# A change to a kernel

A Trainium2 kernel in raw Bass. Each change is traced through the code before it is run; then its result is given, and at the end why.

## The inputs

From the reference program:

~~~python
kernel_name = 'mk_gnn_resnorm_d4_gnn_r8_d2a9d0'
~~~

The reference program's inputs, by name, type and shape:

~~~text
x: float32 [512, 512]
src: int32 [16384]
dst: int32 [16384]
edge_weight: float32 [16384]
L0_gnn_Wqkv: float32 [1536, 512]
L0_gnn_bqkv: float32 [1536]
L0_gnn_Wo: float32 [512, 512]
L0_gnn_bo: float32 [512]
L0_gnn_W1: float32 [512, 512]
L0_gnn_b1: float32 [512]
L0_gnn_g1: float32 [512]
L0_gnn_beta1: float32 [512]
L0_gnn_g2: float32 [512]
L0_gnn_beta2: float32 [512]
L1_gnn_wc: float32 [512, 512]
L1_gnn_wn: float32 [512, 512]
L1_gnn_bias: float32 [512]
L2_gnn_Wq: float32 [512, 512]
L2_gnn_bq: float32 [512]
L2_gnn_Wk: float32 [512, 512]
L2_gnn_bk: float32 [512]
L2_gnn_Wv: float32 [512, 512]
L2_gnn_bv: float32 [512]
L2_gnn_Wo: float32 [512, 512]
L2_gnn_bo: float32 [512]
L2_gnn_W1: float32 [512, 1024]
L2_gnn_b1: float32 [1024]
L2_gnn_W2: float32 [1024, 512]
L2_gnn_b2: float32 [512]
L2_gnn_g1: float32 [512]
L2_gnn_be1: float32 [512]
L2_gnn_g2: float32 [512]
L2_gnn_be2: float32 [512]
L3_gnn_W: float32 [512, 1024]
L3_gnn_b: float32 [512]
~~~

## The kernel

This version passes the check below. Parts that the changes do not touch are left out, as marked.

~~~python
import concourse.bass as bass
from concourse import mybir
from contextlib import ExitStack
FP32 = mybir.dt.float32
BF16 = mybir.dt.bfloat16
FP16 = mybir.dt.float16
I32 = mybir.dt.int32
ALU = mybir.AluOpType
ACT = mybir.ActivationFunctionType
AX = mybir.AxisListType
P = 128
N = 512
D = 512
NB = N // P
H = 8
HD = D // H
E_ = 16384
NT = E_ // P
NG = NT // 2
WIN = 32
NWIN = N // WIN
GI = 4
NI = NG // GI
NEG = -1000000000.0
EPS = 1e-05
SCALE = HD ** -0.5
R = 4
NU = 2 * NB
UN = N // 2
UNIT_HEADS = [0, 2, 4, 6, 1, 3, 5, 7]
def ring_order():
    order = []
    def add(stage, index, engine):
        order.append(((stage,) + tuple(index), engine))
    for b in range(NB):
        add("QT", (b,), "A")
    for b in range(NB):
        add("KT", (b,), "A")
    for b in range(NB):
        add("V", (b,), "A")
    for h in range(H):
        for b in range(NB):
            add("S", (h, b), "A")
    for b in range(NB):
        add("BD", (b,), "D")
    for b in range(NB):
        add("AD", (b,), "A")
    for h in range(H):
        for b in range(NB):
            add("PT", (h, b), "AD"[b % 2])
    for b in range(NB):
        add("OT", (b,), "A")
    for b in range(NB):
        add("WO", (b,), "D")
    for b in range(NB + 1):
        if b < NB:
            add("HT", (b,), "A")
        if b:
            add("W1", (b - 1,), "D")
    for b in range(NB + 1):
        if b < NB:
            add("X1T", (b,), "A")
        if b:
            add("BETA", (b - 1,), "A")
            add("ALPHA", (b - 1,), "D")
    for b in range(NB):
        add("SUM", (b,), "D")
    for b in range(NB):
        add("X2T", (b,), "A")
    for b in range(NB):
        add("KT2", (b,), "A")
    for b in range(NB):
        add("QT2", (b,), "A")
    for b in range(NB):
        add("V2", (b,), "D")
    for u in range(NU):
        for p in range(H // 2):
            add("ST", (u, p), "A")
    for b in range(NB):
        add("OT2", (b,), "A")
    for b in range(NB):
        add("WO2", (b,), "D")
    for b in range(NB):
        add("HT2", (b,), "A")
    for f in range(2 * NB):
        add("FT", (f,), "A")
    for b in range(NB):
        add("FF", (b,), "D")
    for b in range(NB + 1):
        if b < NB:
            add("X3T", (b,), "A")
        if b:
            add("Z1", (b - 1,), "D")
    for b in range(NB):
        add("NST", (b,), "A")
    for b in range(NB):
        add("Z2", (b,), "D")
    return order
ORDER = ring_order()
POS = {name: k for k, (name, _) in enumerate(ORDER)}
EMPTIED = {}
for _k, (_name, _engine) in enumerate(ORDER):
    EMPTIED[_name] = (_engine, 1 + sum(e == _engine for _, e in ORDER[:_k]))
VECTORS_0 = ["bv0", "bo0", "b10", "g10", "be10", "g20", "be20"]
VECTORS_2 = ["bv2", "bo2", "b22", "g12", "be12", "g22", "be22"]
def gnn_program(nc, a, out):
    ctx = ExitStack()
    with ctx:
        def sb(name, shape, dt=FP32):
            return ctx.enter_context(nc.sbuf_tensor(name, shape, dt))
        def sem(name):
            return ctx.enter_context(nc.semaphore(name))
        key_dram = nc.dram_tensor("key_scratch", [NT, P], FP32, kind="Internal").ap()
        X = sb("X", [P, NB, D])
        HH = sb("HH", [P, NB, D])
        RB = sb("RB", [P, NB, D])
        QB = sb("QB", [P, NB, N])
        KB = sb("KB", [P, NB, N])
        VB = sb("VB", [P, NB, D])
        WAF = sb("WAF", [P, 4 * NB * D + 2 * GI * 2 * WIN])
        WA = WAF[:, 0:4 * NB * D].rearrange("p (w b n) -> p w b n", w=4, b=NB)
        XT = WA[:, 3, :, :]
        rhs = WAF[:, :].bitcast(BF16).rearrange("p (t k n) -> p t k n", t=NT + 2 * GI, k=4)
        WB = sb("WB", [P, NB, D])
        WC = sb("WC", [P, NB, D])
        A_SD = sb("A_SD", [P, NB, N])
        W_SD = sb("W_SD", [P, NB, N])
        G = sb("G", [P, E_])
        probs = G[:, :].rearrange("p (k n) -> p k n", n=N)
        wqkv2 = G[:, 0:6144].rearrange("p (w k n) -> p w k n", w=3, k=NB)
        wcn = G[:, 8192:12288].rearrange("p (w k n) -> p w k n", w=2, k=NB)
        w22 = G[:, 12288:16384].rearrange("p (k n) -> p k n", k=2 * NB)
        sT = G[:, 0:8192].rearrange("p (s h n) -> p s h n", s=4, h=H)
        max_tree = G[:, 8192:9216].rearrange("p (h n) -> p h n", h=4)
        sum_tree = G[:, 9216:11264].rearrange("p (s h n) -> p s h n", s=2, h=4)
        share = G[:, 11264:11520]
        NADJ = G[:, 11520:12032].rearrange("p (s n) -> p s n", s=2)
        FT = G[:, 0:4096].rearrange("p (f n) -> p f n", f=2 * NB)
        A_DS = WA[:, 0, :, :]
        B_DS = WA[:, 1, :, :]
        probsT = [XT, WA[:, 2, :, :]]
        vec = sb("vec", [P, 9, D])
        col = sb("col", [P, 6, NB])
        q0s = sb("q0s", [P, 2, NB])
        ident = sb("ident", [P, P])
        ones_row = sb("ones_row", [1, P])
        eps = sb("eps", [P, 1])
        st = sb("st", [P, 2, 8])
        mv = sb("mv", [P, 2, 2])
        sd = sb("sd", [P, 2, 1])
        rstd = sb("rstd", [P, 2, 1])
        nmax = sb("nmax", [P, H * NB])
        psum_of = sb("psum_of", [P, H * NB])
        rsum = sb("rsum", [P, H * NB])
        cnt_s = sb("cnt_s", [P, NB])
        cnt_d = sb("cnt_d", [P, NB])
        rc = sb("rc", [P, 2, NB])
        base_row = sb("base_row", [1, NG + 8])
        base_i = sb("base_i", [1, NG], I32)
        packed_i = sb("packed_i", [1, NI], I32)
        window_i = sb("window_i", [1, NWIN], I32)
        wide_i = sb("wide_i", [1, 1], I32)
        row = sb("row", [1, 4 * P])
        hf = HH[:, :, :].rearrange("p b n -> p (b n)")
        src_i = hf[:, 0:128].bitcast(I32)
        dst_i = hf[:, 128:256].bitcast(I32)
        nat = hf[:, 256:768].rearrange("p (k e) -> p k e", k=4)
        tr = sb("tr", [P, 4, NT + 2 * GI])
        minus_src = sb("minus_src", [P, NT + 2 * GI])
        srcT, dstT, ewT, keyT = (tr[:, k, :] for k in range(4))
        later_mask = hf[:, 768:1024]
        later = hf[:, 1024:1152]
        w_rest = hf[:, 1152:1280]
        dstrel = hf[:, 1280:1280 + NT]
        parts = hf[:, 1408:1408 + 3 * NT // 2].bitcast(BF16).rearrange("p (t k) -> p t k", k=3)
        iota_w = hf[:, 1620:1636].bitcast(FP16)
        mm = hf[:, 1636:1638]
        base_bc = hf[:, 1638:1638 + NG]
        one = sb("one", [P, 1])
        rhs_now = sb("rhs_now", [P, GI, 2, 4, WIN], BF16)
        rf = RB[:, :, :].rearrange("p b n -> p (b n)")
# ... lines 182 to 186 left out
        bank = [ctx.enter_context(nc.psum_tensor(f"bank{i}", [P, 512], FP32)) for i in range(8)]
        ring = bank[4:8]
        group_bank = [bank[i][:, 0:NB * 2 * WIN].rearrange("p (b k n) -> p b k n", b=NB, k=2) for i in range(GI)]
        loads = {}
        def load_sem(name):
            loads[name] = sem("ld_" + name)
            return loads[name]
        ring_full = sem("ring_full")
        act_emptied = sem("act_emptied")
# ... lines 196 to 205 left out
        zeroed = sem("zeroed")
        diag_set = sem("diag_set")
        compared = sem("compared")
        flags_done = sem("flags_done")
        dst_relative = sem("dst_relative")
        src_turned = sem("src_turned")
        windows_ready = sem("windows_ready")
        rhs_pool = sem("rhs_pool")
        rhs_dve = sem("rhs_dve")
        renewed = sem("renewed")
        onehot_act = sem("onehot_act")
        distance_ready = sem("distance_ready")
        rebuild_step = sem("rebuild_step")
        group_full = sem("group_full")
        count_ready = sem("count_ready")
        bias_cleared = sem("bias_cleared")
        group_folded = sem("group_folded")
        group_added = sem("group_added")
        bias_built = sem("bias_built")
        count_built = sem("count_built")
        dve_step = sem("dve_step")
        act_step = sem("act_step")
        pool_step = sem("pool_step")
        row_max = sem("row_max")
        exp_done = sem("exp_done")
        out_full = sem("out_full")
        head_done = sem("head_done")
        out_taken = sem("out_taken")
        stats_ready = sem("stats_ready")
        std_ready = sem("std_ready")
        h_ready = sem("h_ready")
        x_ready = sem("x_ready")
        resid_ready = sem("resid_ready")
        degree_ready = sem("degree_ready")
        centered = sem("centered")
        soft_exp = sem("soft_exp")
        soft_sum = sem("soft_sum")
        soft_ready = sem("soft_ready")
        notadj_ready = sem("notadj_ready")
        out_stored = sem("out_stored")
        block = ctx.enter_context(nc.Block())
        def wait_emptied(eng, name):
            engine, count = EMPTIED[name]
            eng.wait_ge(act_emptied if engine == "A" else dve_emptied, count)
        def wait_full(eng, name):
            eng.wait_ge(ring_full, POS[name] + 1)
        def bank_of(name):
            return ring[POS[name] % R]
        def blocks(w):
            return w.rearrange("(k p) n -> p k n", p=P)
        all_loads = ["src", "dst", "ew", "xT", "wq0", "wk0", "wv0", "x", "wo0", "w10", "wcn", "bias1", "b3",
                     "col", "wqkv2", "wo2", "w12a", "w12b", "w22", "w3a", "w3b"] + VECTORS_0 + VECTORS_2 + \
                    [f"key{c}" for c in range(4)]
        for name in all_loads:
            load_sem(name)
        slot = {v: i for i, v in enumerate(VECTORS_0)} | {v: i for i, v in enumerate(VECTORS_2)} | \
            {"bias1": 7, "b3": 8}
        @block.sync
        def _(sp):
            def load(name, dst, src):
                sp.dma_start(dst, src).then_inc(loads[name], 16)
            def load_vector(name):
                load(name, vec[:, slot[name], :], a[name].partition_broadcast(P))
            load("dst", dst_i, a["dst"].rearrange("(t e) -> t e", e=P))
            load("src", src_i, a["src"].rearrange("(t e) -> t e", e=P))
            load("ew", nat[:, 2, :], a["ew"].rearrange("(t e) -> t e", e=P))
            load("xT", XT[:, :, :], blocks(a["xT"]))
            load("wq0", WA[:, 0, :, :], blocks(a["wqkv0"][:, 0:D]))
            load("col", col[:, :, :], a["cols"].rearrange("p (g k) -> p g k", k=NB))
            sp.wait_ge(key_ready, 1)
            sp.dma_start(key_dram, nat[:, 3, :]).then_inc(key_stored, 16)
            load("wk0", WA[:, 1, :, :], blocks(a["wqkv0"][:, D:2 * D]))
            sp.wait_ge(key_stored, 16)
            flat = key_dram.rearrange("t e -> (t e)")
            for c in range(4):
                load(f"key{c}", G[:, c * 4096:(c + 1) * 4096], flat[c * 4096:(c + 1) * 4096].partition_broadcast(P))
                if c == 0:
                    load("wv0", WA[:, 2, :, :], blocks(a["wqkv0"][:, 2 * D:3 * D]))
                    load("bv0", vec[:, slot["bv0"], :], a["bqkv0"][2 * D:3 * D].partition_broadcast(P))
            load("wo0", WB[:, :, :], blocks(a["wo0"]))
            load("w10", WC[:, :, :], blocks(a["w10"]))
            for v in VECTORS_0[1:] + ["bias1", "b3"]:
                load_vector(v)
            sp.wait_ge(bias_built, 1)
            load("x", X[:, :, :], blocks(a["x"]))
            wait_full(sp, ("BD", NB - 1))
            load("w12b", W_SD[:, :, :], blocks(a["w12"][:, D:2 * D]))
            wait_full(sp, ("PT", H - 1, NB - 1))
            sp.dma_start(wcn[:, 1, :, :], blocks(a["wn"])).then_inc(loads["wcn"], 16)
            sp.dma_start(wcn[:, 0, :, :], blocks(a["wc"])).then_inc(loads["wcn"], 16)
            for k, w in enumerate(("wq2", "wk2", "wv2")):
                sp.dma_start(wqkv2[:, k, :, :], blocks(a[w])).then_inc(loads["wqkv2"], 16)
            wait_full(sp, ("WO", NB - 1))
            load("wo2", WB[:, :, :], blocks(a["wo2"]))
            load("w3a", WA[:, 1, :, :], blocks(a["w3"][0:D, :]))
            load("w3b", WA[:, 2, :, :], blocks(a["w3"][D:2 * D, :]))
            load("w22", w22, a["w22"].rearrange("(k p) n -> p k n", p=P))
            wait_full(sp, ("W1", NB - 1))
            load("w12a", WC[:, :, :], blocks(a["w12"][:, 0:D]))
            sp.wait_ge(x_ready, NB)
            for v in VECTORS_2:
                load_vector(v)
            for b in range(NB):
                sp.wait_ge(h_ready, 2 * NB + b + 1)
                sp.dma_start(out[b * P:(b + 1) * P, :], HH[:, b, :]).then_inc(out_stored, 16)
            sp.wait_ge(out_stored, 16 * NB)
        def tiles_of(c):
            return slice(0, NT) if c is None else slice(c * NT // 4, (c + 1) * NT // 4)
        def windows(eng, c, done=windows_ready):
            n = tiles_of(c).stop - tiles_of(c).start
            eng.tensor_tensor(rhs[:, tiles_of(c), 0, :],
                              iota_w.rearrange("p (k n) -> p k n", k=1).broadcast_to([P, n, WIN]),
                              dstrel[:, tiles_of(c)].rearrange("p (t k) -> p t k", k=1).broadcast_to([P, n, WIN]),
                              ALU.is_equal).then_inc(done, 1)
        def weights(eng, c, done):
            t = tiles_of(c)
            n = t.stop - t.start
            if c is not None:
                eng.wait_ge(windows_ready, c + 1)
                eng.wait_ge(flags_done, c + 1)
            eng.tensor_tensor(rhs[:, t, 1:4, :], rhs[:, t, 0:1, :].broadcast_to([P, n, 3, WIN]),
                              parts[:, t, :].rearrange("p t (k n) -> p t k n", n=1).broadcast_to([P, n, 3, WIN]),
                              ALU.mult).then_inc(done, 1)
        @block.gpsimd
        def _(pool):
            steps = [0]
            def link(ins):
                steps[0] += 1
                ins.then_inc(pool_step, 1)
                pool.wait_ge(pool_step, steps[0])
            link(pool.memset(ident[:, :], 0.0))
            pool.affine_select(out=ident[:, :], in_=ident[:, :], compare_op=ALU.not_equal, fill=1.0, base=0,
                               pattern=[[-1, P]], channel_multiplier=1).then_inc(consts, 1)
            pool.memset(ones_row[:, :], 1.0).then_inc(consts, 1)
            pool.memset(eps[:, :], EPS).then_inc(consts, 1)
            pool.memset(one[:, :], 1.0).then_inc(consts, 1)
            pool.iota(iota_n[:, :], pattern=[[1, N]], base=0, channel_multiplier=0,
                      allow_small_or_imprecise_dtypes=True).then_inc(consts, 1)
            pool.iota(iota_w, pattern=[[1, WIN]], base=0, channel_multiplier=0,
                      allow_small_or_imprecise_dtypes=True).then_inc(consts, 1)
            link(pool.memset(later_mask, 1.0))
            pool.affine_select(out=later_mask, in_=later_mask, compare_op=ALU.is_gt, fill=0.0, base=0,
                               pattern=[[1, 2 * P]], channel_multiplier=-1).then_inc(consts, 1)
            pool.memset(A_SD[:, :, :], 0.0).then_inc(zeroed, 1)
            link(pool.memset(W_SD[:, :, :], NEG))
            for b in range(NB):
                pool.affine_select(out=W_SD[:, b, :], in_=W_SD[:, b, :], compare_op=ALU.not_equal, fill=0.0,
                                   base=b * P, pattern=[[-1, N]], channel_multiplier=1).then_inc(diag_set, 1)
            pool.iota(window_i[:, :], pattern=[[WIN, NWIN]], base=0, channel_multiplier=0).then_inc(zeroed, 1)
            pool.memset(rhs[:, NT:NT + 2 * GI, :, :], 0.0).then_inc(zeroed, 1)
            pool.wait_ge(consts, 7)
            pool.wait_ge(src_turned, 1)
            for c in range(3):
                weights(pool, c, rhs_pool)
            def add_counts(g, q, base):
                pool.wait_ge(count_ready, g + 1)
                pool.wait_ge(group_added, g + GI)
                win = A_SD[:, :, bass.ds(base, WIN)]
                pool.tensor_tensor(win, win, cnt_g[:, q, :, :], ALU.add).then_inc(group_added, 1)
# ... lines 365 to 380 left out
            def resid(out_, x_, vector):
                pool.tensor_tensor(out_, x_, vec[:, slot[vector], :], ALU.add).then_inc(resid_ready, 1)
# ... lines 383 to 422 left out
        def _(act):
            act.wait_ge(loads["col"], 16)
            act.activation(q0s[:, 0, :], col[:, 0, :], ACT.Copy, scale=SCALE).then_inc(act_step, 1)
            act.activation(q0s[:, 1, :], col[:, 2, :], ACT.Copy, scale=SCALE).then_inc(act_step, 1)
            act.wait_ge(act_step, 2)
            def evac(name, dst, bias=None, scale=1.0, func=ACT.Identity, src=None):
                wait_full(act, name)
                src = bank_of(name)[:, :] if src is None else src(bank_of(name))
                if bias is None:
                    ins = act.activation(dst, src, ACT.Copy, scale=scale)
                else:
                    ins = act.activation(dst, src, func, bias=bias, scale=scale)
                ins.then_inc(act_emptied, 1)
            def turned(name, dst, b):
                evac(name, dst[:, :, b * P:(b + 1) * P], src=lambda t: t[:, :].rearrange("p (k n) -> p k n", k=NB))
            n_std = [0]
            def std():
                act.wait_ge(stats_ready, n_std[0] + 1)
                k = n_std[0] % 2
                act.activation(sd[:, k, :], mv[:, k, 1:2], ACT.Sqrt, bias=eps[:, :]).then_inc(std_ready, 1)
                n_std[0] += 1
            def norms_ahead(b, n):
                for _ in range(n if b + 1 < NB else 0):
                    std()
            for b in range(NB):
                evac(("QT", b), QB[:, b, :], bias=q0s[:, 0, b:b + 1], scale=SCALE)
            for b in range(NB):
                evac(("KT", b), KB[:, b, :], bias=col[:, 1, b:b + 1])
            def groups(q):
                return 2 if q == GI - 2 else 1
            def src_distance(t, q):
                act.activation(distance[:, q, :], iota_n[:, :], ACT.Abs, bias=minus_src[:, bass.ds(t, 1)]).then_inc(
                    distance_ready, groups(q))
            def src_onehot(count, q):
                act.wait_ge(distance_ready, count)
                act.activation(oh[:, q, 1, :], distance[:, q, :], ACT.Relu, bias=one[:, :],
                               scale=-1.0).then_inc(onehot_act, groups(q))
# ... lines 460 to 472 left out
            def take_counts(g, t_next, q):
                act.wait_ge(group_full, g + 1)
                act.wait_ge(group_added, g + 1)
                act.activation(cnt_g[:, q, :, :], group_bank[q][:, :, 0, :], ACT.Copy).then_inc(count_ready, 1)
                if q < GI - 1:
                    src_distance(t_next, q)
                    src_onehot(g + (GI + 1), q)
# ... lines 480 to 494 left out
            def exp0(h, b):
                k = h * NB + b
                act.wait_ge(row_max, k + 1)
                act.activation(probs[:, k, :], probs[:, k, :], ACT.Exp, bias=nmax[:, k:k + 1], scale=-1.0,
                               accum_out=psum_of[:, k:k + 1]).then_inc(exp_done, 1)
# ... lines 500 to 509 left out
            for b in range(NB):
                turned(("OT", b), XT, b)
            std()
            for b in range(NB):
                norms_ahead(b, 1)
                turned(("HT", b), XT, b)
            std()
            std()
            for b in range(NB + 1):
                if b < NB:
                    norms_ahead(b, 2)
                    turned(("X1T", b), XT, b)
                if b:
                    evac(("BETA", b - 1), KB[:, b - 1, :])
            for b in range(NB):
                std()
            for b in range(NB):
                turned(("X2T", b), XT, b)
            for b in range(NB):
                evac(("KT2", b), KB[:, b, :], bias=col[:, 3, b:b + 1])
            for b in range(NB):
                evac(("QT2", b), QB[:, b, :], bias=q0s[:, 1, b:b + 1], scale=SCALE)
            def exp2(u):
                act.wait_ge(centered, u + 1)
                act.activation(sT[:, u % 4, :, :], sT[:, u % 4, :, :], ACT.Exp).then_inc(soft_exp, 1)
# ... lines 535 to 545 left out
            for b in range(NB):
                turned(("OT2", b), XT, b)
            std()
            for b in range(NB):
                norms_ahead(b, 1)
                turned(("HT2", b), XT, b)
            for f in range(2 * NB):
                evac(("FT", f), FT[:, f, :], bias=col[:, 4 + f // NB, f % NB:f % NB + 1], func=ACT.Relu)
            std()
            std()
            for b in range(NB):
                norms_ahead(b, 2)
                turned(("X3T", b), XT, b)
            for b in range(NB):
                evac(("NST", b), QB[:, b, :])
# ... lines 561 to 563 left out
        def _(dve):
            steps = [0]
            def link(ins):
                steps[0] += 1
                ins.then_inc(dve_step, 1)
                dve.wait_ge(dve_step, steps[0])
# ... lines 570 to 643 left out
            def renew(t, q):
                for j in range(1 + q // (GI - 1)):
                    dve.tensor_scalar(oh[:, q, j, :], iota_n[:, :], srcT[:, bass.ds(t + j, 1)], None, ALU.is_equal)
                dve.tensor_copy(rhs_now[:, q, :, :, :], rhs[:, bass.ds(t, 2), :, :]).then_inc(renewed, 1)
# ... lines 648 to 650 left out
            def window_start(word, q):
                return dve.snap((((word >> (7 * q)) & 127) * 4).with_bounds(min_val=0, max_val=N - WIN))
            def clear(g, q, base):
                win = W_SD[:, :, bass.ds(base, WIN)]
                dve.wait_ge(count_ready, g + 1)
                dve.wait_ge(group_folded, g + GI)
                dve.scalar_tensor_tensor(out=win, in0=cnt_g[:, q, :, :], scalar=0.0, in1=win,
                                         op0=ALU.is_equal, op1=ALU.mult).then_inc(bias_cleared, 1)
                return win
            def fold(g, t_next, q, win):
                dve.wait_ge(bias_cleared, g + 1)
                dve.tensor_tensor(win, win, group_bank[q][:, :, 1, :], ALU.add).then_inc(group_folded, 1)
                renew(t_next, q)
# ... lines 664 to 698 left out
            def row_least(h, b):
                k = h * NB + b
                dve.tensor_tensor_reduce(out=probs[:, k, :], in0=probs[:, k, :], in1=B_DS[:, b, :],
                                         scale=-1.0, scalar=3.0e38, op0=ALU.add, op1=ALU.min,
                                         accum_out=nmax[:, k:k + 1]).then_inc(row_max, 1)
# ... lines 704 to 729 left out
            for b in range(NB):
                dve.wait_ge(out_full, b + 1)
                dve.tensor_tensor(HH[:, b, :].rearrange("p (h d) -> p h d", h=H),
                                  bank[b][:, :].rearrange("p (h d) -> p h d", h=H),
                                  by_row[:, b, :].rearrange("p (h d) -> p h d", d=1).broadcast_to([P, H, HD]),
                                  ALU.mult).then_inc(out_taken, 1)
            n_ln = [0]
            resids = [0]
            def stats(z):
                k = n_ln[0] % 2
                link(dve.bn_stats(st[:, k, 0:6], z))
                dve.bn_aggr(mv[:, k, :], st[:, k, 0:6]).then_inc(stats_ready, 1)
                dve.wait_ge(std_ready, n_ln[0] + 1)
                link(dve.reciprocal(rstd[:, k, :], sd[:, k, :]))
                n_ln[0] += 1
                return mv[:, k, 0:1], rstd[:, k, :]
            def norm(dst, z, done):
                mu, r = stats(z)
                dve.tensor_scalar(dst, z, mu, r, ALU.subtract, ALU.mult).then_inc(done, 1)
            def norm_affine(dst, z, gain, shift, after):
                mu, r = stats(z)
                link(dve.scalar_tensor_tensor(out=z, in0=z, scalar=mu, in1=vec[:, slot[gain], :],
                                              op0=ALU.subtract, op1=ALU.mult))
                return dve.scalar_tensor_tensor(out=dst, in0=z, scalar=r, in1=shift, op0=ALU.mult, op1=ALU.add)
            def take(name, dst, resid):
                wait_full(dve, name)
                dve.tensor_tensor(dst, bank_of(name)[:, :], resid, ALU.add).then_inc(dve_emptied, 1)
                wait_emptied(dve, name)
            def take_scaled(name, dst, scale, resid):
                wait_full(dve, name)
                dve.scalar_tensor_tensor(out=dst, in0=bank_of(name)[:, :], scalar=scale, in1=resid, op0=ALU.mult,
                                         op1=ALU.add).then_inc(dve_emptied, 1)
                wait_emptied(dve, name)
            for v in ("g10", "be10", "g20"):
                dve.wait_ge(loads[v], 16)
            for b in range(NB):
                dve.wait_ge(resid_ready, b + 1)
                take(("WO", b), HH[:, b, :], RB[:, b, :])
                norm_affine(HH[:, b, :], HH[:, b, :], "g10", vec[:, slot["be10"], :], None).then_inc(h_ready, 1)
            for b in range(NB):
                dve.wait_ge(resid_ready, 2 * NB + b + 1)
                take(("W1", b), HH[:, b, :], RB[:, b, :])
                link(norm_affine(X[:, b, :], HH[:, b, :], "g20", QB[:, b, :], None))
                norm(X[:, b, :], X[:, b, :], x_ready)
            for b in range(NB):
                dve.wait_ge(resid_ready, 3 * NB + b + 1)
                take(("ALPHA", b), RB[:, b, :], RB[:, b, :])
            for b in range(NB):
                take_scaled(("SUM", b), HH[:, b, :], rc[:, 0, b:b + 1], RB[:, b, :])
                norm(X[:, b, :], HH[:, b, :], x_ready)
            dve.wait_ge(loads["bv2"], 16)
            for b in range(NB):
                wait_full(dve, ("V2", b))
                dve.tensor_tensor(VB[:, b, :], bank_of(("V2", b))[:, :], vec[:, slot["bv2"], :],
                                  ALU.add).then_inc(dve_emptied, 1)
            def center(u):
                x = sT[:, u % 4, :, :]
                if u:
                    dve.wait_ge(centered, u)
                wait_emptied(dve, ("ST", u, H // 2 - 1))
                link(dve.tensor_tensor(max_tree[:, :, :], x[:, 0:4, :], x[:, 4:8, :], ALU.max))
                link(dve.tensor_tensor(max_tree[:, 0:2, :], max_tree[:, 0:2, :], max_tree[:, 2:4, :], ALU.max))
                link(dve.tensor_tensor(max_tree[:, 0, :], max_tree[:, 0, :], max_tree[:, 1, :], ALU.max))
                dve.tensor_tensor(x, x, max_tree[:, 0:1, :].broadcast_to([P, H, UN]),
                                  ALU.subtract).then_inc(centered, 1)
            def weigh(u):
                e = sT[:, u % 4, :, :]
                edges = A_DS[:, u // 2, u % 2 * UN:(u % 2 + 1) * UN]
                if u >= 2:
                    dve.wait_ge(head_done, H + u - 2)
                dve.tensor_scalar(NADJ[:, u % 2, :], edges, 0.0, 1.0 / H, ALU.is_equal,
                                  ALU.mult).then_inc(notadj_ready, 1)
                dve.wait_ge(soft_sum, u + 1)
                link(dve.reciprocal(share, sum_tree[:, u % 2, 0, :]))
                link(dve.scalar_tensor_tensor(out=share, in0=edges, scalar=0.0, in1=share, op0=ALU.is_gt,
                                              op1=ALU.mult))
                dve.tensor_tensor(e, e, share.rearrange("p (h n) -> p h n", h=1).broadcast_to([P, H, UN]),
                                  ALU.mult).then_inc(soft_ready, 1)
                dve.wait_ge(soft_ready, u + 1)
            for u in range(NU + 2):
                if u < NU:
                    center(u)
                if u >= 2:
                    weigh(u - 2)
            for v in ("g12", "be12", "g22"):
                dve.wait_ge(loads[v], 16)
            for b in range(NB):
                dve.wait_ge(resid_ready, 4 * NB + b + 1)
                take(("WO2", b), HH[:, b, :], RB[:, b, :])
                norm_affine(HH[:, b, :], HH[:, b, :], "g12", vec[:, slot["be12"], :], None).then_inc(h_ready, 1)
            for b in range(NB):
                dve.wait_ge(resid_ready, 6 * NB + b + 1)
                take(("FF", b), HH[:, b, :], RB[:, b, :])
                link(norm_affine(X[:, b, :], HH[:, b, :], "g22", VB[:, b, :], None))
                norm(X[:, b, :], X[:, b, :], x_ready)
            for b in range(NB):
                dve.wait_ge(resid_ready, 7 * NB + b + 1)
                take(("Z1", b), RB[:, b, :], RB[:, b, :])
            for b in range(NB):
                take_scaled(("Z2", b), HH[:, b, :], rc[:, 1, b:b + 1], RB[:, b, :])
                norm(HH[:, b, :], HH[:, b, :], h_ready)
        @block.tensor
        def _(pe):
            def claim(name):
                k = POS[name]
                if k >= R:
                    wait_emptied(pe, ORDER[k - R][0])
                return bank_of(name)
            def product(name, lhs, rhs_, n_k=NB):
                t = claim(name)
                for k in range(n_k):
                    last = nc.tensor.matmul(t[:, :], lhs(k), rhs_(k), start=(k == 0), stop=(k == n_k - 1))
                last.then_inc(ring_full, 1)
            def turn(name, block_of):
                t = claim(name)
                for k in range(NB):
                    last = nc.tensor.transpose(t[:, k * P:(k + 1) * P], block_of(k), ident[:, :])
                last.then_inc(ring_full, 1)
            def cols(t, k, b):
                return t[:, k, b * P:(b + 1) * P]
            pe.wait_ge(consts, 7)
            pe.wait_ge(tile_ranges, 2)
            for k in range(2):
                last = nc.tensor.matmul(bank[3][0:1, k * P:(k + 1) * P], mm[:, k:k + 1], ident[:, :], start=True,
                                        stop=True)
            last.then_inc(ranges_turned, 1)
            pe.wait_ge(loads["ew"], 16)
            for k in range(4):
                last = nc.tensor.transpose(bank[2][:, k * P:(k + 1) * P], nat[:, k, :], ident[:, :])
            last.then_inc(edges_turned, 1)
            pe.wait_ge(base_ready, 1)
            nc.tensor.matmul(bank[3][:, 2 * P:2 * P + NG], ones_row[:, :], base_row[:, 0:NG], start=True,
                             stop=True).then_inc(base_spread, 1)
            pe.wait_ge(loads["xT"], 16)
            pe.wait_ge(loads["wq0"], 16)
            for b in range(NB):
                product(("QT", b), lambda k: cols(WA[:, 0, :, :], k, b), lambda k: XT[:, k, :])
            pe.wait_ge(loads["wk0"], 16)
            for b in range(NB):
                product(("KT", b), lambda k: cols(WA[:, 1, :, :], k, b), lambda k: XT[:, k, :])
            pe.wait_ge(loads["wv0"], 16)
            pe.wait_ge(loads["bv0"], 16)
            for b in range(NB):
                t = claim(("V", b))
                nc.tensor.matmul(t[:, :], ones_row[:, :], vec[0:1, slot["bv0"], :], start=True, stop=False)
                for k in range(NB):
                    last = nc.tensor.matmul(t[:, :], cols(XT, k, b), WA[:, 2, k, :], start=False, stop=(k == NB - 1))
                last.then_inc(ring_full, 1)
            wait_emptied(pe, ("KT", NB - 1))
# ... lines 879 to 881 left out
                    nc.tensor.matmul(claim(("S", h, b))[:, :], QB[r, h // 2, b * P:(b + 1) * P], KB[r, h // 2, :],
                                     start=True, stop=True).then_inc(ring_full, 1)
# ... lines 884 to 910 left out
            for b in range(NB):
                turn(("BD", b), lambda k: cols(W_SD, k, b))
            pe.wait_ge(count_built, 1)
            for b in range(NB):
                turn(("AD", b), lambda k: cols(A_SD, k, b))
            wait_emptied(pe, ("V", NB - 1))
            for h in range(H + 1):
                if h < H:
                    for b in range(NB):
                        pe.wait_ge(exp_done, h * NB + b + 1)
                        turn(("PT", h, b), lambda k: cols(probs, h * NB + b, k))
                if h == 0:
                    continue
                g = h - 1
                wait_emptied(pe, ("PT", g, NB - 2))
                wait_emptied(pe, ("PT", g, NB - 1))
                for b in range(NB):
                    for m in range(NB):
                        last = nc.tensor.matmul(bank[b][:, g * HD:(g + 1) * HD],
                                                probsT[g % 2][:, m, b * P:(b + 1) * P],
                                                VB[:, m, g * HD:(g + 1) * HD], start=(m == 0), stop=(m == NB - 1))
                    if g == H - 1:
                        last.then_inc(out_full, 1)
                if g < H - 1:
                    last.then_inc(head_done, 1)
            for b in range(NB):
                pe.wait_ge(out_taken, b + 1)
                turn(("OT", b), lambda k: cols(HH, b, k))
            pe.wait_ge(loads["wo0"], 16)
            for b in range(NB):
                wait_emptied(pe, ("OT", b))
                product(("WO", b), lambda k: cols(XT, k, b), lambda k: WB[:, k, :])
            pe.wait_ge(loads["w10"], 16)
            for b in range(NB + 1):
                if b < NB:
                    pe.wait_ge(h_ready, b + 1)
                    turn(("HT", b), lambda k: cols(HH, b, k))
                if b:
                    wait_emptied(pe, ("HT", b - 1))
                    product(("W1", b - 1), lambda k: cols(XT, k, b - 1), lambda k: WC[:, k, :])
            pe.wait_ge(loads["wcn"], 32)
            for b in range(NB + 1):
                if b < NB:
                    pe.wait_ge(x_ready, b + 1)
                    turn(("X1T", b), lambda k: cols(X, b, k))
                if b:
                    wait_emptied(pe, ("X1T", b - 1))
                    product(("BETA", b - 1), lambda k: cols(XT, k, b - 1), lambda k: wcn[:, 1, k, :])
                    product(("ALPHA", b - 1), lambda k: cols(XT, k, b - 1), lambda k: wcn[:, 0, k, :])
            wait_emptied(pe, ("BETA", NB - 1))
            for b in range(NB):
                product(("SUM", b), lambda k: cols(A_DS, k, b), lambda k: KB[:, k, :])
            for b in range(NB):
                pe.wait_ge(x_ready, NB + b + 1)
                turn(("X2T", b), lambda k: cols(X, b, k))
            wait_emptied(pe, ("X2T", NB - 1))
            pe.wait_ge(loads["wqkv2"], 48)
            for b in range(NB):
                product(("KT2", b), lambda k: cols(wqkv2[:, 1, :, :], k, b), lambda k: XT[:, k, :])
            for b in range(NB):
                product(("QT2", b), lambda k: cols(wqkv2[:, 0, :, :], k, b), lambda k: XT[:, k, :])
            for b in range(NB):
                product(("V2", b), lambda k: cols(XT, k, b), lambda k: wqkv2[:, 2, k, :])
            def heads_out(u):
                m = u // 2
                pe.wait_ge(notadj_ready, u + 1)
                pe.wait_ge(soft_ready, u + 1)
                for j in range(2):
                    b = u % 2 * 2 + j
                    n = slice(j * P, (j + 1) * P)
                    def others(start, stop):
                        return nc.tensor.matmul(bank[b][:, :], NADJ[:, u % 2, n], VB[:, m, :], start=start,
                                                stop=stop, skip_group_check=True)
                    if m < NB - 1:
                        others(m == 0, False)
                    for i, h in enumerate(UNIT_HEADS):
                        last = nc.tensor.matmul(bank[b][:, h * HD:(h + 1) * HD], sT[:, u % 4, i, n],
                                                VB[:, m, h * HD:(h + 1) * HD], start=False, stop=False,
                                                skip_group_check=True)
                    if m == NB - 1:
                        others(False, True).then_inc(out_full, 1)
                if m < NB - 1:
                    last.then_inc(head_done, 1)
            wait_emptied(pe, ("KT2", NB - 1))
            wait_emptied(pe, ("QT2", NB - 1))
            for u in range(NU + 3):
                if u < NU:
                    m, n = u // 2, slice(u % 2 * UN, (u % 2 + 1) * UN)
                    for p in range(H // 2):
                        t = claim(("ST", u, p))
                        for i, h in enumerate(UNIT_HEADS[2 * p:2 * p + 2]):
                            r = slice((h % 2) * HD, (h % 2 + 1) * HD)
                            last = nc.tensor.matmul(t[:, i * UN:(i + 1) * UN], KB[r, h // 2, m * P:(m + 1) * P],
                                                    QB[r, h // 2, n], start=True, stop=True)
                        last.then_inc(ring_full, 1)
                if u == 3:
                    wait_emptied(pe, ("V2", NB - 1))
                if u >= 3:
                    heads_out(u - 3)
            for b in range(NB):
                pe.wait_ge(out_taken, NB + b + 1)
                turn(("OT2", b), lambda k: cols(HH, b, k))
            pe.wait_ge(loads["wo2"], 16)
            for b in range(NB):
                wait_emptied(pe, ("OT2", b))
                product(("WO2", b), lambda k: cols(XT, k, b), lambda k: WB[:, k, :])
            for b in range(NB):
                pe.wait_ge(h_ready, NB + b + 1)
                turn(("HT2", b), lambda k: cols(HH, b, k))
            wait_emptied(pe, ("HT2", NB - 1))
            pe.wait_ge(loads["w12a"], 16)
            pe.wait_ge(loads["w12b"], 16)
            for f in range(2 * NB):
                w1 = WC if f < NB else W_SD
                product(("FT", f), lambda k: cols(w1, k, f % NB), lambda k: XT[:, k, :])
            wait_emptied(pe, ("FT", 2 * NB - 1))
            pe.wait_ge(loads["w22"], 16)
            for b in range(NB):
                product(("FF", b), lambda k: cols(FT, k, b), lambda k: w22[:, k, :], n_k=2 * NB)
            pe.wait_ge(loads["w3a"], 16)
            for b in range(NB + 1):
                if b < NB:
                    pe.wait_ge(x_ready, 2 * NB + b + 1)
                    turn(("X3T", b), lambda k: cols(X, b, k))
                if b:
                    wait_emptied(pe, ("X3T", b - 1))
                    product(("Z1", b - 1), lambda k: cols(XT, k, b - 1), lambda k: WA[:, 1, k, :])
            for b in range(NB):
                product(("NST", b), lambda k: cols(X, k, b), lambda k: A_SD[:, k, :])
            wait_emptied(pe, ("NST", NB - 1))
            pe.wait_ge(loads["w3b"], 16)
            for b in range(NB):
                product(("Z2", b), lambda k: cols(QB, k, b), lambda k: WA[:, 2, k, :])
def kernel(x, src, dst, edge_weight, L0_gnn_Wqkv, L0_gnn_bqkv, L0_gnn_Wo, L0_gnn_bo, L0_gnn_W1, L0_gnn_b1,
           L0_gnn_g1, L0_gnn_beta1, L0_gnn_g2, L0_gnn_beta2, L1_gnn_wc, L1_gnn_wn, L1_gnn_bias, L2_gnn_Wq,
           L2_gnn_bq, L2_gnn_Wk, L2_gnn_bk, L2_gnn_Wv, L2_gnn_bv, L2_gnn_Wo, L2_gnn_bo, L2_gnn_W1, L2_gnn_b1,
           L2_gnn_W2, L2_gnn_b2, L2_gnn_g1, L2_gnn_be1, L2_gnn_g2, L2_gnn_be2, L3_gnn_W, L3_gnn_b):
    import numpy as np
    import concourse.bacc as bacc
    from concourse.bass_utils import run_bass_kernel_spmd
    def turned(w):
        return np.ascontiguousarray(np.asarray(w).T)
    arrays = {
        "x": x, "xT": turned(x), "src": src, "dst": dst, "ew": edge_weight,
        "wqkv0": turned(L0_gnn_Wqkv), "bqkv0": L0_gnn_bqkv, "wo0": turned(L0_gnn_Wo), "bo0": L0_gnn_bo,
        "w10": turned(L0_gnn_W1), "b10": L0_gnn_b1, "g10": L0_gnn_g1, "be10": L0_gnn_beta1, "g20": L0_gnn_g2,
        "be20": L0_gnn_beta2, "wc": L1_gnn_wc, "wn": L1_gnn_wn, "bias1": L1_gnn_bias,
        "wq2": L2_gnn_Wq, "wk2": L2_gnn_Wk, "wv2": L2_gnn_Wv,
        "bv2": L2_gnn_bv, "wo2": L2_gnn_Wo, "bo2": L2_gnn_bo, "w12": L2_gnn_W1,
        "w22": L2_gnn_W2, "b22": L2_gnn_b2, "g12": L2_gnn_g1, "be12": L2_gnn_be1, "g22": L2_gnn_g2,
        "be22": L2_gnn_be2, "w3": turned(L3_gnn_W), "b3": L3_gnn_b,
    }
    per_feature = [np.asarray(v).reshape(-1, P).T for v in
                   (np.asarray(L0_gnn_bqkv)[:2 * D], L2_gnn_bq, L2_gnn_bk, L2_gnn_b1)]
    arrays["cols"] = np.concatenate(per_feature, axis=1)
    arrays = {f"in_{k}": np.ascontiguousarray(v) for k, v in arrays.items()}
    nc = bacc.Bacc("TRN2", target_bir_lowering=False, num_devices=1)
    aps = {k[3:]: nc.dram_tensor(k, v.shape, mybir.dt.from_np(v.dtype), kind="ExternalInput").ap()
           for k, v in arrays.items()}
    out = nc.dram_tensor("out_x", (N, D), FP32, kind="ExternalOutput").ap()
# ... lines 1071 to 1074 left out
~~~

## The check

Each version is built for the chip and then run in the instruction-level simulator with its race detector on. The run must end, and the outputs must be finite and agree with the reference within bounds. A version can fail by a data race, a semaphore race, a deadlock, NaN or inf, wrong values, a read of memory that it has not written, or a refusal by the build. The simulator fills memory that was never written with NaN and refuses most reads of bytes that still belong to an earlier tile.

## Change 1, to the kernel above

~~~diff
--- before.py
+++ after.py
@@ -67,15 +67,17 @@
         add("SUM", (b,), "D")
     for b in range(NB):
         add("X2T", (b,), "A")
+        if 1 <= b <= 2:
+            add("V2", (b - 1,), "D")
     for b in range(NB):
         add("KT2", (b,), "A")
     for b in range(NB):
         add("QT2", (b,), "A")
-    for b in range(NB):
-        add("V2", (b,), "D")
     for u in range(NU):
         for p in range(H // 2):
             add("ST", (u, p), "A")
+        if 1 <= u <= 2:
+            add("V2", (u + 1,), "D")
     for b in range(NB):
         add("OT2", (b,), "A")
     for b in range(NB):
@@ -778,10 +780,12 @@
                 take_scaled(("SUM", b), HH[:, b, :], rc[:, 0, b:b + 1], RB[:, b, :])
                 norm(X[:, b, :], HH[:, b, :], x_ready)
             dve.wait_ge(loads["bv2"], 16)
-            for b in range(NB):
+            def values2(b):
                 wait_full(dve, ("V2", b))
                 dve.tensor_tensor(VB[:, b, :], bank_of(("V2", b))[:, :], vec[:, slot["bv2"], :],
                                   ALU.add).then_inc(dve_emptied, 1)
+            values2(0)
+            values2(1)
             def center(u):
                 x = sT[:, u % 4, :, :]
                 if u:
@@ -809,6 +813,8 @@
             for u in range(NU + 2):
                 if u < NU:
                     center(u)
+                if 1 <= u <= 2:
+                    values2(u + 1)
                 if u >= 2:
                     weigh(u - 2)
             for v in ("g12", "be12", "g22"):
@@ -960,17 +966,20 @@
             wait_emptied(pe, ("BETA", NB - 1))
             for b in range(NB):
                 product(("SUM", b), lambda k: cols(A_DS, k, b), lambda k: KB[:, k, :])
+            def values2(b):
+                wait_emptied(pe, ("X2T", b))
+                product(("V2", b), lambda k: cols(XT, k, b), lambda k: wqkv2[:, 2, k, :])
+            pe.wait_ge(loads["wqkv2"], 48)
             for b in range(NB):
                 pe.wait_ge(x_ready, NB + b + 1)
                 turn(("X2T", b), lambda k: cols(X, b, k))
+                if 1 <= b <= 2:
+                    values2(b - 1)
             wait_emptied(pe, ("X2T", NB - 1))
-            pe.wait_ge(loads["wqkv2"], 48)
             for b in range(NB):
                 product(("KT2", b), lambda k: cols(wqkv2[:, 1, :, :], k, b), lambda k: XT[:, k, :])
             for b in range(NB):
                 product(("QT2", b), lambda k: cols(wqkv2[:, 0, :, :], k, b), lambda k: XT[:, k, :])
-            for b in range(NB):
-                product(("V2", b), lambda k: cols(XT, k, b), lambda k: wqkv2[:, 2, k, :])
             def heads_out(u):
                 m = u // 2
                 pe.wait_ge(notadj_ready, u + 1)
@@ -1003,9 +1012,10 @@
                             last = nc.tensor.matmul(t[:, i * UN:(i + 1) * UN], KB[r, h // 2, m * P:(m + 1) * P],
                                                     QB[r, h // 2, n], start=True, stop=True)
                         last.then_inc(ring_full, 1)
-                if u == 3:
-                    wait_emptied(pe, ("V2", NB - 1))
+                if 1 <= u <= 2:
+                    values2(u + 1)
                 if u >= 3:
+                    wait_emptied(pe, ("V2", (u - 3) // 2))
                     heads_out(u - 3)
             for b in range(NB):
                 pe.wait_ge(out_taken, NB + b + 1)
~~~

### Trace

1. The diff, in order.
- `ring_order`: V2 leaves its place after QT2. V2(0) and V2(1) follow X2T(1) and X2T(2); V2(2) and V2(3) follow the four ST entries of u=1 and u=2. `POS` and `EMPTIED` shift.
- DVE: the V2 loop becomes `values2(b)`, writing VB from a ring bank. It is called for 0 and 1 before the units, and for 2 and 3 after `center(1)` and `center(2)`.
- PE: `values2(b)` waits for X2T(b) emptied, then reads XT and `wqkv2[:, 2]`. The `wqkv2` load wait moves before the X2T turns, and the old V2 loop goes.
- PE unit loop: `values2(u + 1)` for u=1,2. The wait on V2(3) at u=3 becomes `wait_emptied(pe, ("V2", (u - 3) // 2))`.

2. Does the PE issue order match `ORDER`? Let s be the position of SUM(0). The table gives SUM s..s+3, X2T(0) s+4, X2T(1) s+5, V2(0) s+6, X2T(2) s+7, V2(1) s+8, X2T(3) s+9, KT2 s+10..s+13, QT2 s+14..s+17, ST(0,·) s+18..s+21, ST(1,·) s+22..s+25, V2(2) s+26, ST(2,·) s+27..s+30, V2(3) s+31, ST(3,0) s+32. PE turns X2T(1), then calls `values2(0)`; at u=1 it issues four ST products, then `values2(2)`. The orders agree, so each `ring_full` count names the right product.

3. Do the DVE empties keep table order? The table has SUM(0..3), V2(0), V2(1), V2(2), V2(3), WO2. The program runs SUM(0..3), `values2(0)`, `values2(1)`, `center(0)`, `center(1)`, `values2(2)`, `center(2)`, `values2(3)`. `center` does not increment `dve_emptied`. The counts agree.

4. Can the early V2 products hang? V2(0) needs SUM(2) emptied (its ring predecessor, s+2) and X2T(0) emptied. ACT runs four `std()` calls before X2T evacuations; those need stats from SUM(0..3), all of which PE issued already. X2T(2) needs SUM(3) emptied and `x_ready` of NB+3, neither of which depends on V2. KT2(0) at s+10 needs V2(0) emptied; DVE reaches that after the fourth norm and the `bv2` load, which SP starts at `x_ready` NB. KT2(2) at s+12 needs V2(1), likewise reachable. No cycle appears here.

5. Are XT and the weights ready for V2(0)? `pe.wait_ge(loads["wqkv2"], 48)` now precedes it and counts three DMAs of 16. `turned(("X2T", b), XT, b)` writes columns b*128..b*128+127 for every k, and the V2(b) product reads exactly `cols(XT, k, b)`. The wait on X2T(b) covers those columns. The later turns write disjoint columns of XT. For KT2, `wait_emptied(pe, ("X2T", NB - 1))` remains.

6. Is VB complete when `heads_out` reads it? `heads_out(0)` and `heads_out(1)` run at u=3,4 with m=0 and wait V2(0); u=5,6 wait V2(1); u=7,8 wait V2(2); u=9,10 wait V2(3). Here m equals (u-3)//2 each time, which is the block read, `VB[:, m, ...]`. The reduced wait covers each read.

7. How long does `wqkv2[:, 2]` stay intact? The views are `wqkv2 = G[:, 0:6144]` with w=3, k=4, n=512, and `sT = G[:, 0:8192]` with s=4, h=8, n=256. So wv2 occupies G columns 4096..6143, with k=0 at 4096..4607, k=1 at 4608..5119, k=2 at 5120..5631 and k=3 at 5632..6143. One sT slot is 8*256 = 2048 columns, so slot 2 occupies 4096..6143, the same bytes. Slots 0 and 1 cover wq2 and wk2, whose last readers, QT2 and KT2, still precede ST(0,0).

8. Who writes slot 2, and when? The ACT lines that evacuate ST are left out. Printed lines fix the effect: all ST entries are `"A"`, and `center(u)` waits only for `wait_emptied(dve, ("ST", u, H // 2 - 1))` before reading `sT[:, u % 4, :, :]`. The scores of u=2 therefore reach slot 2 through ACT evacuations, two heads or 512 columns each for p=0..3.

9. Is V2(2) safe? It is issued at s+26, before ST(2,0) at s+27. The Trainium skill states that matmuls start and complete in program order, so `ring_full` for ST(2,0) implies V2(2) has completed. ACT cannot write slot 2 for u=2 earlier. That read closes.

10. Is V2(3) safe? It is issued at s+31, after ST(2,0..3). Its `claim` takes k-R = s+27 and waits for ST(2,0) emptied. That is the evacuation writing columns 4096..4607, the k=0 block of wv2. So V2(3) cannot start until part of its weights has been replaced by scores. This overwrite is ordered and certain; its result is a wrong VB[:, 3, :].

11. What orders the remaining three evacuations against V2(3)? ST(2,1), ST(2,2) and ST(2,3) write columns 4608..6143. Their printed `evac` form begins with `wait_full(act, name)`, needing counts s+29, s+30 and s+31, all reached before V2(3)'s matmuls complete. PE in `values2(3)` waits for X2T(3) and, through the claim, ST(2,0) only. Thus k=1 reads columns 4608..5119 while ACT may be writing ST(2,1) there; k=2 and k=3 meet the next two writes likewise. Neither side waits for the other.

12. Could a later wait cover it? `center(2)` waits for ST(2,3) emptied and subtracts in place in slot 2, without waiting for V2(3) full. DVE reaches `wait_full` of V2(3) only afterwards. That adds a second write with no order against the PE read. PE's next claim, ST(3,0) at s+32, waits on ST(2,1), but comes after V2(3)'s matmuls. An ACT wait for V2(3) full before evacuating ST(2,0) would itself deadlock with the claim in step 10, and no printed line holds back the later three.

13. Do the ring banks hold otherwise? V2(3) at s+31 uses the bank of ST(2,0), already emptied; the claims retain the distance of four. No further PSUM fault appears.

14. Ranking. Wrong values follow from step 10 on any schedule, yet they would be judged only at the output comparison. Steps 11 and 12 show unordered ACT and DVE writes against PE reads of the same SBUF columns, which the race detector meets while u=2 is processed. The forecast is a data race on G columns 4608..6143, with a deterministic corruption behind it.

Verdict before the run: it fails with a data race (chance of passing: 3 in 100).

### Result

The version failed with a data race.

~~~text
RaceCondition: Single-core race (core 0)
READ(G) without proper synchronization with prior op WRITE(G) which is Activation instruction #319, but this READ is only synchronized with Activation instructions through #318.
Prior Instruction I-962 : ACT Activation wait:S[ring_full]>=141 out=[dt.float32@G_set+4608:[[16384, 128], [1, 512]]] in=[dt.float32@bank4_set:[[512, 128], [1, 512]], 0, 1, 0] func=ActivationFunctionType.Copy  update:S[act_emptied]++1
Current Instruction I-4174 :  PE Matmult out=[dt.float32@bank7_set:[[512, 128], [1, 512]]] in=[dt.float32@G_set+4608:[[16384, 128], [1, 512]], dt.float32@WAF_set+7040:[[8704, 128], [1, 128]]] start_tensor_calc=False stop_tensor_calc=False tile_size=(128, 128) tile_position=(0, 0) 
~~~

## Trying a fix

Step 11 found it. The write on `G_set+4608` from `bank4` at `ring_full` 141 evacuates ST(2,1). The read into `bank7`, with `WAF_set+7040` (XT, k=1, b=3), is V2(3)'s k=1 matmul. V2(3) has to be issued before ST(2,0).

~~~diff
--- before.py
+++ after.py
@@ -77,6 +77,6 @@
         for p in range(H // 2):
             add("ST", (u, p), "A")
-        if 1 <= u <= 2:
-            add("V2", (u + 1,), "D")
+        if u <= 1:
+            add("V2", (u + 2,), "D")
     for b in range(NB):
         add("OT2", (b,), "A")
@@ -814,6 +814,6 @@
                 if u < NU:
                     center(u)
-                if 1 <= u <= 2:
-                    values2(u + 1)
+                if u <= 1:
+                    values2(u + 2)
                 if u >= 2:
                     weigh(u - 2)
@@ -1013,6 +1013,6 @@
                                                     QB[r, h // 2, n], start=True, stop=True)
                         last.then_inc(ring_full, 1)
-                if 1 <= u <= 2:
-                    values2(u + 1)
+                if u <= 1:
+                    values2(u + 2)
                 if u >= 3:
                     wait_emptied(pe, ("V2", (u - 3) // 2))
~~~

V2(2) moves to s+22 and V2(3) to s+27, before ST(2,0) at s+28, so `wait_full` for any u=2 score covers the last read of `wqkv2[:, 2]`. Table, PE and DVE orders agree. The new claims, ST(1,3) on V2(2) and ST(2,3) on V2(3), need only `center(0)` and `center(1)` first, so no cycle appears. The left-out ACT loop is the remaining risk, and likely a small one. Chance of passing: 94 in 100.

The patched version passed the check.

The pass confirms that V2(3), ahead of ST(2,0), reads slot 2 safely; it does not prove each moved hunk alone, and the patched version was not run on a chip. This cures the fault without a new wait. V2(2), already safe, also moves a unit earlier, and nothing follows unit 2 now. "V2(3) has to be issued before ST(2,0)" holds only while wv2 shares slot 2 and the evacuations of unit 2 wait for nothing of V2(3) beyond their own `ring_full` counts. The forecast's "likely" rests on left-out ACT lines.

## Why change 1 failed

The deciding rule comes from the code and the message: weights must stay until their last reader has finished. In the passing kernel all V2 products stood before ST(0,0), and evacuations wait for `ring_full`, which protected wv2.

A chip would be harmed: the claim itself requires scores to have replaced the k=0 weights, so VB block 3 is wrong whatever the timing (not run).

The trace in hindsight. Steps 10 and 11 decided it. Step 8 has one false phrase: `center(u)` "waits only for" the ST evacuation, while the code also has `if u: dve.wait_ge(centered, u)`; this leaves the finding intact. The trace relied on left-out ACT lines for the slot 2 writes, and the message settles those for ST(2,1). The deterministic overwrite of step 10 and the `center(2)` write of step 12 were not reported; the patched version has neither, since V2(3) now comes before all ST entries of u=2.

To carry over. When a product is moved later past other ring entries, check every operand's aliased storage against the writes those entries trigger, including the one its own bank claim waits for.
